# A change to a kernel

A Trainium2 kernel in Tile. Each change is traced through the code before it is run; then its result is given, and at the end why.

## The inputs

From the reference program:

~~~python
kernel_name = 'mk_seq_postln_d1_jaxref_r8_7bf0c0'
~~~

The reference program's inputs, by name, type and shape:

~~~text
L0_attn_x: float32 [4, 1024, 128]
L0_attn_Wq: float32 [128, 128]
L0_attn_bq: float32 [128]
L0_attn_Wk: float32 [128, 128]
L0_attn_bk: float32 [128]
L0_attn_Wv: float32 [128, 128]
L0_attn_bv: float32 [128]
L0_attn_Wa: float32 [16, 128]
L0_attn_ba: float32 [16]
L0_attn_Wb: float32 [16, 128]
L0_attn_bb: float32 [16]
L0_attn_conv_q: float32 [128, 1, 4]
L0_attn_conv_k: float32 [128, 1, 4]
L0_attn_conv_v: float32 [128, 1, 4]
L0_attn_Wo: float32 [128, 128]
L0_attn_bo: float32 [128]
L0_ffn_in_proj_w: float32 [384, 128]
L0_ffn_in_proj_b: float32 [384]
L0_ffn_out_w: float32 [128, 128]
L0_ffn_out_b: float32 [128]
L0_ffn_gate_w: float32 [8, 128]
L0_ffn_gate_b: float32 [8]
L0_ffn_w1: float32 [8, 512, 128]
L0_ffn_b1: float32 [8, 512]
L0_ffn_w2: float32 [8, 128, 512]
L0_ffn_b2: float32 [8, 128]
L0_ffn_ln1_g: float32 [128]
L0_ffn_ln1_b: float32 [128]
L0_ffn_ln2_g: float32 [128]
L0_ffn_ln2_b: float32 [128]
~~~

## The kernel

This version passes the check below. Parts that the changes do not touch are left out, as marked.

~~~python
from contextlib import ExitStack
import concourse.bass as bass
import concourse.tile as tile
from concourse import mybir
from concourse._compat import with_exitstack
from concourse.masks import make_identity
F32 = mybir.dt.float32
I32 = mybir.dt.int32
U32 = mybir.dt.uint32
AF = mybir.ActivationFunctionType
ALU = mybir.AluOpType
AX = mybir.AxisListType
ADD, SUB, MUL = ALU.add, ALU.subtract, ALU.mult
P = 128
B, N, C = 4, 1024, 128
H, DH = 16, 8
HD = DH // 2
KC = 4
T = 128
NCHUNK = N // T
J = 8
NB = T // J
# ... lines 23 to 36 stand in the diff
    return j * (j + 1) // 2
@with_exitstack
def delta_moe_kernel(ctx: ExitStack, tc: tile.TileContext, d: dict, out: bass.AP):
    nc = tc.nc
    const = ctx.enter_context(tc.tile_pool(name="const", bufs=1))
    pa = ctx.enter_context(tc.tile_pool(name="pa", bufs=1))
    pr = ctx.enter_context(tc.tile_pool(name="pr", bufs=1))
    pl = ctx.enter_context(tc.tile_pool(name="pl", bufs=1))
    psum = ctx.enter_context(
        tc.tile_pool(name="psum", bufs=2, space=bass.MemoryType.PSUM)
    )
    dram = ctx.enter_context(
# ... lines 49 to 55 stand in the diff
    make_identity(nc, ident)
    wqkv = ct([P, 3, C], "wqkv")
    nc.sync.dma_start(wqkv, d["wqkvT"])
    bqkv = ct([P, 3], "bqkv")
    nc.sync.dma_start(bqkv, d["bqkv"])
    cw = ct([P, 3, KC], "cw")
    nc.sync.dma_start(cw, d["cw"])
    wab0 = ct([P, 2, H], "wab0")
    nc.sync.dma_start(wab0, d["wabT"])
    bab = ct([P, 2], "bab")
    nc.sync.dma_start(bab, d["bab"])
    diag = ct([P, 3, KC, P], "diag")
    for i in range(3):
        for j in range(KC):
            nc.vector.tensor_scalar(
                diag[:, i, j, :], ident, cw[:, i, j : j + 1], None, MUL
            )
    wab = ct([P, 2, H, 2], "wab")
    for f in range(2):
        nc.vector.tensor_copy(wab[:, :, :, f], wab0)
    eps_ln = ct([P, 4], "eps_ln")
    nc.vector.memset(eps_ln, 1e-5)
    neg_half = ct([P, 4], "neg_half")
# ... lines 79 to 85 stand in the diff
    out_w = ct([P, C], "out_w")
    gate_w = ct([P, E], "gate_w")
    gate_b = ct([P, E], "gate_b")
    rows = {}
    for name in ("ln2_g", "ln2_b"):
        rows[name] = ct([P, C], name)
    bias = ct([1, 2, C], "bias")
    ln1 = ct([P, 2], "ln1")
    before = ct([P, E, E], "before")
    def load_layer_weights():
# ... lines 96 to 99 left out
        nc.sync.dma_start(gate_w, d["gate_wT"])
        nc.sync.dma_start(gate_b, d["gate_b"].partition_broadcast(P))
        for name, t in rows.items():
            nc.sync.dma_start(t, d[name].partition_broadcast(P))
# ... lines 104 to 110 stand in the diff
    head_sum = ct([P, H, 2], "head_sum")
    nc.gpsimd.memset(head_sum, 1.0)
    nc.gpsimd.affine_select(
        out=head_sum,
# ... lines 115 to 130 left out
    half_sum = ct([P, 2, H, 2], "half_sum")
# ... lines 132 to 134 left out
    spread = ct([P, B, 2, H, DH], "spread")
# ... lines 136 to 147 left out
        nc.tensor.matmul(ps, lhsT=spread[:, b, 0], rhs=t, start=True, stop=True)
    earlier = ct([P, P], "earlier")
# ... lines 150 to 157 left out
        channel_multiplier=-1,
    )
    all_ones = ct([P, P], "all_ones")
    nc.vector.memset(all_ones, 1.0)
# ... lines 162 to 169 stand in the diff
        t = dram.tile([NT * P, C], F32, tag=f"sorted{n}", name=f"sorted{n}", bufs=1)
        sorted_rows.append(t)
    def clear_sorted():
        zero = work("zero")[:, 0 : 4 * C]
        nc.vector.memset(zero, 0.0)
        for t in sorted_rows:
            for i in range(0, NT, 4):
                m = min(4, NT - i)
                nc.sync.dma_start(
                    t[i * P : (i + m) * P].rearrange("(i p) c -> p i c", p=P),
# ... lines 180 to 234 stand in the diff
        return t[:, None, :].to_broadcast([P, m, t.shape[-1]])
# ... lines 236 to 242 stand in the diff
        ys = []
        for i in range(3):
            ps = psum.tile([P, B, T], F32, tag="pa", name=f"ps_c{c}_{i}")
            for j in range(KC):
# ... lines 247 to 253 left out
            y = pa.tile([P, B, T], F32, tag="conv", name=f"conv{c}_{i}", bufs=4)
            ys.append(y)
            nc.scalar.activation(y, ps, AF.Silu)
            if i < 2:
                sq = pa.tile([P, B, T], F32, tag="conv", name=f"sq{c}_{i}", bufs=4)
                nc.scalar.activation(sq, y, AF.Square)
                for b in range(B):
                    nc.tensor.matmul(
                        ps_n[:, i, b : b + 1],
                        lhsT=sq[:, b, :],
                        rhs=all_ones[:, 0:1],
                        start=True,
                        stop=True,
                    )
        rn = pr.tile([P, 2 * B], F32, tag="rn", name=f"rn{c}", bufs=2)
        nc.vector.tensor_copy(rn, ps_n.rearrange("p i b -> p (i b)"))
# ... lines 270 to 278 stand in the diff
                dt[:, :, j, 0 : j + 1],
                dt[:, :, j - 1, 0 : j + 1],
                av[:, :, j : j + 1].to_broadcast([P, NB, j + 1]),
                MUL,
            )
        nb = pr.tile([P, NB, J], F32, tag="nb", name=f"nb{c}")
        gp.tensor_scalar(nb, bb.rearrange("p (n j) -> p n j", j=J), -1.0, None, MUL)
        nbg = pr.tile([P, NB, J], F32, tag="nbg", name=f"nbg{c}")
        gp.tensor_tensor(nbg, nb, dt[:, :, :, 0], MUL)
        coef = pr.tile([P, NB, PAIRS], F32, tag="coef", name=f"coef{c}")
        for j in range(1, J):
            gp.tensor_tensor(
                coef[:, :, pair(j, 0) : pair(j, j)],
                dt[:, :, j, 1 : j + 1],
                nb[:, :, j : j + 1].to_broadcast([P, NB, j]),
                MUL,
            )
        def normalised(out, i, name):
            ps = psum.tile([P, B, T], F32, tag="pa", name=f"ps_{name}{c}")
            for b in range(B):
                nc.tensor.matmul(
                    ps[:, b, :],
                    lhsT=rn[:, i * B + b : i * B + b + 1].to_broadcast([P, P]),
                    rhs=ident,
                    start=True,
                    stop=True,
                )
            nc.vector.tensor_tensor(out, ps, ys[i], MUL)
        def spread_by(out, t, y, name):
            ps = psum.tile([P, B, T], F32, tag="pa", name=f"ps_{name}{c}")
            for b in range(B):
                spread_heads(ps[:, b, :], b, t)
            nc.vector.tensor_tensor(out, ps, y, MUL)
        def flat(t):
# ... lines 313 to 322 stand in the diff
        spread_by(x[:, 1], bb, ys[2], "b")
        kd = pa.tile([P, B, T], F32, tag="kd", name=f"kd{c}")
        spread_by(kd, dt[:, :, J - 1, 1 : J + 1], k, "last")
        leave(1, kd)
        kv = k.rearrange("p b (n j) -> p (b n) j", j=J)
        ps = psum.tile([P, NB * PAIRS], F32, tag="pa", name=f"ps_kk{c}")
        for g in range(2):
            kk = work(f"kk{c}_{g}")[:, 0 : BN // 2 * PAIRS]
            kk = kk.rearrange("p (n q) -> p n q", q=PAIRS)
            cut = slice(g * BN // 2, (g + 1) * BN // 2)
            for j in range(1, J):
                gp.tensor_tensor(
                    kk[:, :, pair(j, 0) : pair(j, j)],
                    kv[:, cut, 0:j],
                    kv[:, cut, j : j + 1].to_broadcast([P, BN // 2, j]),
                    MUL,
                )
            for m in range(2):
                b = 2 * g + m
                nc.tensor.matmul(
                    ps[32 * b : 32 * b + 32, :],
                    lhsT=head_sum,
                    rhs=kk[:, m * NB : (m + 1) * NB, :],
# ... lines 346 to 349 left out
        nc.vector.tensor_tensor(nl, ps, nl, MUL)
        nlc = pa.tile([P, B, NB * PAIRS], F32, tag="nlc", name=f"nlc{c}")
        for b in range(B):
            ps = psum.tile([P, NB * PAIRS], F32, tag="pa", name=f"ps_nl{c}_{b}")
            spread_heads(ps, b, nl)
            nc.scalar.copy(nlc[:, b, :], ps)
        nlv = nlc.rearrange("p b (n q) -> p (b n) q", q=PAIRS)
        xv = x.rearrange("p x b (n j) -> p x (b n) j", j=J)
        for j in range(1, J):
            t = work(f"row{c}_{j}")[:, 0 : 2 * BN * (j + 1)]
            t = t.rearrange("p (x n i) -> p x n i", x=2, i=j + 1)
            nc.scalar.copy(t[:, :, :, j], xv[:, :, :, j])
            gp.tensor_tensor(
                t[:, :, :, 0:j],
                xv[:, :, :, 0:j],
                nlv[:, None, :, pair(j, 0) : pair(j, j)].to_broadcast([P, 2, BN, j]),
# ... lines 366 to 371 stand in the diff
            return bounce[i].rearrange("b (h e) t -> (b h) e t", e=n)
        ks = pr.tile([P, DH, T], F32, tag="kd_r", name=f"kd_r{c}", bufs=2)
        for f in range(2):
            nc.sync.dma_start(ks[f::2], rows_of(1, DH))
        w = work(f"w{c}")[:, 0 : DH * T].rearrange("p (e t) -> p e t", e=DH)
        for f in range(2):
            nc.sync.dma_start(w[f::2], rows_of(2, DH))
        u0 = pr.tile([P, HD, T], F32, tag="u0", name=f"u0_{c}", bufs=2)
        nc.sync.dma_start(u0, rows_of(3, HD))
        wt = []
        for g in range(2):
            t = pr.tile([P, T // 2, DH], F32, tag="wt", name=f"wt{c}_{g}", bufs=3)
# ... lines 384 to 396 stand in the diff
        su_back = dram.tile([B, P, NB * DH + T], F32, tag="su_back", name=f"su_back{c}")
# ... lines 398 to 404 stand in the diff
                        z1[:, m, :, :, DH], u0[:, :, (n + m) * J : (n + m + 1) * J]
                    )
            here = ring[:, n % (2 * RING), :]
            s = here[:, 0 : HD * DH].rearrange("p (d e) -> p d e", e=DH)
            u = here[:, HD * DH :].rearrange("p (d j) -> p d j", j=J)
            cut = slice(n * J, (n + 1) * J)
            here_cut = slice(n % HALF * J, (n % HALF + 1) * J)
            z1n = z1[:, n % SUBB]
            nc.vector.tensor_tensor(
                z1n[:, :, :, 0:DH],
                s[:, :, None, :].to_broadcast([P, HD, J, DH]),
                wt[n // HALF][:, None, here_cut, :].to_broadcast([P, HD, J, DH]),
                MUL,
            )
            nc.vector.tensor_reduce(u, z1n, AX.X, ADD)
            final = c == NCHUNK - 1 and n == NB - 1
            if not final:
                p3 = pr.tile(
                    [P, HD, DH, J + 1], F32, tag="p3", name=f"p3_{c}_{n}", bufs=2
# ... lines 424 to 427 left out
                nc.vector.tensor_tensor(
                    p3[:, :, :, 0:J],
                    u[:, :, None, :].to_broadcast([P, HD, DH, J]),
                    ks[:, None, :, cut].to_broadcast([P, HD, DH, J]),
                    MUL,
                )
                nc.vector.tensor_reduce(
                    ring[:, (n + 1) % (2 * RING), 0 : HD * DH].rearrange(
# ... lines 436 to 438 left out
                    AX.X,
                    ADD,
                )
            if n % RING == RING - 1:
                m = n + 1 - RING
                su = ring[:, m % (2 * RING) : m % (2 * RING) + RING]
                nc.scalar.copy(
# ... lines 446 to 448 left out
                    su[:, :, 0 : HD * DH].rearrange("p n (d e) -> p n d e", e=DH),
                )
                nc.scalar.copy(
                    su_out[
                        :, :, NB * DH + m * J : NB * DH + (m + RING) * J
                    ].rearrange("p d (n j) -> p n d j", j=J),
                    su[:, :, HD * DH :].rearrange("p n (d j) -> p n d j", j=J),
                )
# ... lines 457 to 467 stand in the diff
        nc.sync.dma_start(sc, su_back[:, :, 0 : NB * DH].rearrange("b c t -> c b t"))
        k = pr.tile([P, HD, T], F32, tag="k_r", name=f"k_r{c}")
        nc.sync.dma_start(k, bounce[0].rearrange("b (h e) t -> (b h) e t", e=HD))
# ... lines 471 to 480 stand in the diff
                    t[:, :, row_of(j) - r0 : row_of(j + 1) - r0],
                    uv[:, :, 0 : j + 1],
# ... lines 483 to 489 stand in the diff
                    lhsT=head_sum,
                    rhs=t[:, b * NB : (b + 1) * NB],
                    start=True,
                    stop=True,
                )
            for j in js:
                nc.vector.tensor_tensor(
                    qu[:, :, row_of(j) : row_of(j + 1)],
                    ps[:, :, row_of(j) - r0 : row_of(j + 1) - r0],
# ... lines 499 to 508 stand in the diff
                sc[:, b]
                .rearrange("p (n e) -> p n e", e=DH)[:, :, :, None]
                .to_broadcast([P, NB, DH, J]),
                gv[:, b, :, None, :].to_broadcast([P, NB, DH, J]),
                MUL,
            )
            for f in range(2):
                nc.tensor.matmul(
                    ps_o[32 * b : 32 * b + 32],
                    lhsT=half_sum[:, f],
                    rhs=t[:, :, f * HD : (f + 1) * HD, :],
                    start=(f == 0),
                    stop=(f == 1),
                )
        o = pr.tile([P, HD, T], F32, tag="o", name=f"o{c}")
# ... lines 524 to 530 stand in the diff
                kv[:, :, :, 0 : j + 1],
                qu[:, :, None, row_of(j) : row_of(j + 1)].to_broadcast(
                    [P, NB, HD, j + 1]
                ),
                MUL,
            )
            nc.vector.tensor_reduce(ov[:, :, :, j], t, AX.X, ADD)
        nc.vector.tensor_tensor(ov, ps_o, ov, ADD)
        back = dram.tile([B, P, T], F32, tag="back", name=f"back{c}")
        nc.sync.dma_start(back.rearrange("b (h e) t -> (b h) e t", e=HD), o)
        outs[c] = back
    def tile2k(name, tag="tmp", bufs=3):
# ... lines 543 to 558 stand in the diff
                y[:, s, :],
                r[:, s, :],
                AF.Identity,
                bias=nm[:, s : s + 1],
                scale=rs[:, s : s + 1],
            )
    def row(t):
        return t[:, None, :].to_broadcast([P, B, C])
    def transposed(t, y, c, name, gain=None):
        ps = psum.tile([P, B, P], F32, tag="pc", name=f"ps_{name}{c}")
        for s in range(B):
            nc.tensor.transpose(ps[:, s, :], t[:, s, :], ident)
        if gain is None:
            nc.scalar.copy(y, ps)
        else:
            nc.scalar.activation(
                y, ps, AF.Identity, bias=gain[:, 1:2], scale=gain[:, 0:1]
            )
    routed = {}
    def attend(c):
# ... lines 579 to 585 stand in the diff
        r1 = tile2k(f"r1_{c}")
        ps = psum.tile([P, B, C], F32, tag="pc", name=f"ps_y{c}")
        for b in range(B):
            nc.tensor.matmul(
                ps[:, b, :], lhsT=all_ones[0:1, :], rhs=bias[:, 0], start=True, stop=False
            )
            nc.tensor.matmul(
# ... lines 593 to 599 stand in the diff
        x1Tf = x1T.rearrange("p s t -> p (s t)")
        def projected(i):
            ps = psum.tile([P, B, T], F32, tag="pc", name=f"ps_qkv{c}_{i}")
            nc.tensor.matmul(
                ps,
                lhsT=in_w[:, i * C : (i + 1) * C],
# ... lines 606 to 611 left out
        for i in (1, 2):
            t = tile2k(f"kv{c}_{i}", "kv", 2)
            nc.scalar.activation(t, projected(i), AF.Identity, bias=in_b[:, i : i + 1])
            kv.append(t)
        ps_q = projected(0)
        ps = psum.tile([P, B, T // 2], F32, tag="pc", name=f"ps_sc{c}")
        for s in range(B):
            prod = tile2k(f"prod{c}_{s}", "prod", 3)
            nc.vector.scalar_tensor_tensor(
                prod,
                ps_q[:, s : s + 1, :].to_broadcast([P, B, T]),
                in_b[:, 0:1],
                kv[0],
                ADD,
                MUL,
            )
            for f in range(2):
                nc.tensor.matmul(
                    ps[32 * s : 32 * s + 32],
                    lhsT=half_sum[:, f],
                    rhs=prod[:, :, f * T // 2 : (f + 1) * T // 2],
# ... lines 633 to 635 left out
        mx = small([P, T // 2], f"mx{c}")
        nc.vector.tensor_reduce(mx, ps.rearrange("p s t -> p t s"), AX.X, ALU.max)
        sc = small([P, B, T // 2], f"sc{c}")
        nc.vector.tensor_tensor(
            sc, ps, mx[:, None, :].to_broadcast([P, B, T // 2]), SUB
        )
        nc.scalar.activation(sc, sc, AF.Exp, scale=float(DH) ** -0.5)
        den = small([P, T // 2], f"den{c}")
        nc.vector.tensor_reduce(den, sc.rearrange("p s t -> p t s"), AX.X, ADD)
        nc.vector.reciprocal(den, den)
        nc.vector.tensor_tensor(
            sc, sc, den[:, None, :].to_broadcast([P, B, T // 2]), MUL
        )
        ps_ao = psum.tile([P, B, C], F32, tag="pc", name=f"ps_ao{c}")
        for s in range(B):
            ps = psum.tile([P, B, T], F32, tag="pc", name=f"ps_a{c}_{s}")
# ... lines 652 to 659 left out
            cx = tile2k(f"cx{c}_{s}", "prod", 3)
            nc.vector.tensor_tensor(cx, ps, kv[1], MUL)
            nc.tensor.matmul(
                ps_ao[:, s, :],
                lhsT=all_ones[0:1, :],
                rhs=bias[:, 1],
# ... lines 666 to 668 left out
            for o in range(B):
# ... lines 670 to 672 left out
                    rhs=out_w,
                    start=False,
                    stop=(o == B - 1),
# ... lines 676 to 684 stand in the diff
        for s in range(B):
            nc.tensor.matmul(
                ps[:, s, :], lhsT=x2T[:, s, :], rhs=gate_w, start=True, stop=True
            )
        pb = small([P, B, E], f"pb{c}")
        nc.vector.tensor_tensor(
            pb, ps, gate_b[:, None, :].to_broadcast([P, B, E]), ADD
        )
        g4 = small([P, B], f"gm{c}")
        nc.vector.tensor_reduce(g4, pb, AX.X, ALU.max)
        nc.vector.tensor_tensor(pb, pb, g4[:, :, None].to_broadcast([P, B, E]), SUB)
        nc.scalar.activation(pb, pb, AF.Exp)
        g5 = small([P, B], f"gs{c}")
        nc.vector.tensor_reduce(g5, pb, AX.X, ADD)
        nc.vector.reciprocal(g5, g5)
        nc.vector.tensor_tensor(pb, pb, g5[:, :, None].to_broadcast([P, B, E]), MUL)
        gt_ = small([P, B, E, E], f"gt{c}")
        eq = small([P, B, E, E], f"eq{c}")
        other = pb[:, :, None, :].to_broadcast([P, B, E, E])
        own = pb[:, :, :, None].to_broadcast([P, B, E, E])
        nc.vector.tensor_tensor(gt_, other, own, ALU.is_gt)
        nc.vector.tensor_tensor(eq, other, own, ALU.is_equal)
        nc.vector.tensor_tensor(
            eq, eq, before[:, None, :, :].to_broadcast([P, B, E, E]), MUL
        )
# ... lines 710 to 716 stand in the diff
        nc.vector.tensor_tensor(best[:, 1], mask, best[:, 0], SUB)
        cb = small([P, B, E], f"cb{c}")
        nc.vector.tensor_tensor(cb, mask, pb, MUL)
        g6 = small([P, B], f"gd{c}")
# ... lines 721 to 819 stand in the diff
                AF.Identity,
# ... lines 821 to 839 stand in the diff
                        lhsT=w1[:, f * P : (f + 1) * P],
                        rhs=xlT[:, i, :],
# ... lines 842 to 910 stand in the diff
    def at(n):
        return i["attn_" + n]
    def ff(n):
        return i["ffn_" + n]
    def heads(v):
        return np.tile(np.repeat(v, 2), B)
    a = {
        "x": at("x"),
        "wqkvT": np.stack([at(n).T for n in ("Wq", "Wk", "Wv")], 1),
        "bqkv": np.stack([at(n) for n in ("bq", "bk", "bv")], 1),
        "cw": np.stack([at(n)[:, 0, :] for n in ("conv_q", "conv_k", "conv_v")], 1),
        "wabT": np.stack([at("Wa").T, at("Wb").T], 1),
        "bab": np.stack([heads(at("ba")), heads(at("bb"))], 1),
        "woT": at("Wo").T,
        "in_wT": ff("in_proj_w").T,
        "in_bT": ff("in_proj_b").reshape(3, C).T,
        "out_wT": ff("out_w").T,
        "gate_wT": ff("gate_w").T,
        "wp": np.concatenate(
            [
                ff("w1").transpose(0, 2, 1),
                ff("w2")
                .transpose(0, 2, 1)
                .reshape(E, NF, P, C)
# ... lines 935 to 944 stand in the diff
    }
    for n in ("gate_b", "ln2_g", "ln2_b"):
        a[n] = ff(n)
    return {n: np.ascontiguousarray(v) for n, v in a.items()}
def kernel(**inputs):
# ... lines 950 to 958 left out
    out = nc.dram_tensor("out", (B, N, C), F32, kind="ExternalOutput").ap()
# ... lines 960 to 963 left out
~~~

## The check

Each version is built for the chip and then run in the instruction-level simulator with its race detector on. The run must end, and the outputs must be finite and agree with the reference within bounds. A version can fail by a data race, a semaphore race, a deadlock, NaN or inf, wrong values, a read of memory that it has not written, or a refusal by the build. The simulator fills memory that was never written with NaN and refuses most reads of bytes that still belong to an earlier tile. Tile gives a tile its slot at its first write; tiles of one tag take their slots in the order in which the code first writes them, while other ready work may be reordered; a deadlock over slots is found when the kernel is built.

## Change 1, to the kernel above

~~~diff
--- before.py
+++ after.py
@@ -23,14 +23,16 @@
 BN = B * NB
 PAIRS = J * (J - 1) // 2
 ROWS = PAIRS + J
-SUBB = 4
+SUBB = 2
 HALF = NB // 2
 RING = 4
 E, F = 8, 512
 NF = F // P
-NT = 2 * B * T // P + E - 1
+GROUP = 2
+NT = 2 * B * T * GROUP // P + E - 1
+STEPS = B * T * GROUP // P
 Q = 4
-WP = F + NF * C + NF
+WP = F + NF * C + NF + 1
 def pair(j, i):
     return j * (j - 1) // 2 + i
 def row_of(j):
@@ -49,7 +51,9 @@
         tc.tile_pool(name="bounce", bufs=2, space=bass.MemoryType.DRAM)
     )
     def work(name):
-        return pr.tile([P, 1536], F32, tag="work", name=name, bufs=3)
+        return pr.tile([P, DH * T], F32, tag="work", name=name, bufs=2)
+    def out_work(name):
+        return pr.tile([P, DH * T], F32, tag="out_work", name=name, bufs=2)
     def ct(shape, name):
         return const.tile(shape, F32, tag=name, name=name)
     ident = ct([P, P], "ident")
@@ -79,7 +83,6 @@
     nc.vector.memset(neg_half, -0.5)
     half = ct([P, 2 * B], "half")
     nc.vector.memset(half, 0.5)
-    b2 = ct([E, C], "b2")
     wo = ct([P, C], "wo")
     in_w = ct([P, 3 * C], "in_w")
     in_b = ct([P, 3], "in_b")
@@ -104,7 +107,6 @@
         nc.sync.dma_start(bias[:, 0, :], d["bo"])
         nc.sync.dma_start(bias[:, 1, :], d["out_b"])
         nc.sync.dma_start(ln1, d["ln1"])
-        nc.sync.dma_start(b2, d["b2"])
         nc.gpsimd.memset(before, 0.0)
         for e in range(1, E):
             nc.gpsimd.memset(before[:, e, 0:e], 1.0)
@@ -162,8 +164,8 @@
     count = ct([P, NT], "count")
     for i in range(NT):
         nc.vector.memset(count[:, i : i + 1], float(i))
-    steps = ct([P, Q], "steps")
-    for i in range(Q):
+    steps = ct([P, STEPS], "steps")
+    for i in range(STEPS):
         nc.vector.memset(steps[:, i : i + 1], float(i * P))
     sorted_rows = []
     for n in range(2):
@@ -180,55 +182,75 @@
                     zero[:, 0 : m * C].rearrange("p (i c) -> p i c", c=C),
                 )
     decay = []
-    for n in range(2):
+    for n in range(3):
         t = ct([P, NB, J, J + 1], f"decay{n}")
         nc.gpsimd.memset(t, 0.0)
         for j in range(J):
             nc.gpsimd.memset(t[:, :, j, j + 1], 1.0)
         decay.append(t)
-    zs, gates = {}, {}
+    zs, gates, ends = {}, {}, [None]
     def project(c):
-        xt = pa.tile([P, B, C], F32, tag="xt", name=f"xt{c}", bufs=2)
+        xt = pa.tile([P, B, C], F32, tag="xt", name=f"xt{c}", bufs=1)
+        n = T if c < NCHUNK - 1 else T - 1
         nc.sync.dma_start(
-            xt, d["x"][:, c * T : (c + 1) * T, :].rearrange("b t c -> t b c")
+            xt[0:n], d["x"][:, c * T + 1 : c * T + 1 + n, :].rearrange("b t c -> t b c")
         )
         ps = psum.tile([P, B, T], F32, tag="pa", name=f"ps_xT{c}")
         for b in range(B):
-            nc.tensor.transpose(ps[:, b, :], xt[:, b, :], ident)
+            nc.tensor.transpose(ps[:, b, 0:n], xt[0:n, b, :], ident[0:n, 0:n])
         xT = pa.tile([P, B, T], F32, tag="xT", name=f"xT{c}")
-        nc.scalar.copy(xT, ps)
-        z = pa.tile([P, 3, B, T + 3], F32, tag="z", name=f"z{c}", bufs=2)
-        zs[c] = z
-        for i in range(3):
-            ps = psum.tile([P, B, T], F32, tag="pa", name=f"ps_z{c}_{i}")
-            nc.tensor.matmul(ps, lhsT=wqkv[:, i, :], rhs=xT, start=True, stop=True)
-            nc.scalar.activation(
-                z[:, i, :, 2 : T + 2], ps, AF.Silu, bias=bqkv[:, i : i + 1]
-            )
+        nc.scalar.copy(xT[:, :, 0:n], ps[:, :, 0:n])
+        z = pa.tile([P, 3, B, T + 3], F32, tag="z", name=f"z{c}", bufs=1)
+        g = pr.tile([P, 2, T + 1], F32, tag="gates", name=f"gates{c}", bufs=2)
         zf = z.rearrange("p i b t -> p (i b) t")
+        def gates_of(xT, col, n, name):
+            ps = psum.tile([P, 2, T], F32, tag="pa", name=f"ps_g{name}")
+            for b in range(B):
+                for i in range(2):
+                    nc.tensor.matmul(
+                        ps[32 * b : 32 * b + 32, i, 0:n],
+                        lhsT=wab[:, i, :, :],
+                        rhs=xT[:, b, 0:n],
+                        start=True,
+                        stop=True,
+                    )
+            for i in range(2):
+                nc.scalar.activation(
+                    g[:, i, col : col + n],
+                    ps[:, i, 0:n],
+                    AF.Sigmoid,
+                    bias=bab[:, i : i + 1],
+                )
+        def z_of(xT, col, n, name):
+            for i in range(3):
+                ps = psum.tile([P, B, n], F32, tag="pa", name=f"ps_z{name}_{i}")
+                nc.tensor.matmul(
+                    ps, lhsT=wqkv[:, i, :], rhs=xT[:, :, 0:n], start=True, stop=True
+                )
+                nc.scalar.activation(
+                    z[:, i, :, col : col + n], ps, AF.Silu, bias=bqkv[:, i : i + 1]
+                )
         if c == 0:
-            nc.gpsimd.memset(zf[:, :, 0:2], 0.0)
+            x0 = pa.tile([B, C], F32, tag="x0", name="x0")
+            nc.sync.dma_start(x0, d["x"][:, 0, :])
+            ps = psum.tile([P, B], F32, tag="pa", name="ps_x0")
+            nc.tensor.transpose(ps, x0, ident[0:B, 0:B])
+            x0T = pa.tile([P, B, 1], F32, tag="x0T", name="x0T")
+            nc.vector.tensor_copy(x0T[:, :, 0], ps)
+            nc.vector.memset(zf[:, :, 0:2], 0.0)
+            z_of(x0T, 2, 1, "first")
+            gates_of(x0T, 0, 1, "first")
         else:
-            before_z = zs[c - 1].rearrange("p i b t -> p (i b) t")
-            nc.gpsimd.tensor_copy(zf[:, :, 0:2], before_z[:, :, T : T + 2])
-            nc.gpsimd.tensor_copy(before_z[:, :, T + 2 : T + 3], zf[:, :, 2:3])
+            nc.gpsimd.tensor_copy(zf[:, :, 0:3], ends[0])
+            nc.gpsimd.tensor_copy(g[:, :, 0], gates[c - 1][:, :, T])
+        z_of(xT, 3, n, c)
+        gates_of(xT, 1, n, c)
         if c == NCHUNK - 1:
             nc.gpsimd.memset(zf[:, :, T + 2 : T + 3], 0.0)
-        ps = psum.tile([P, 2, T], F32, tag="pa", name=f"ps_g{c}")
-        for b in range(B):
-            for i in range(2):
-                nc.tensor.matmul(
-                    ps[32 * b : 32 * b + 32, i, :],
-                    lhsT=wab[:, i, :, :],
-                    rhs=xT[:, b, :],
-                    start=True,
-                    stop=True,
-                )
-        g = pr.tile([P, 2, T], F32, tag="gates", name=f"gates{c}", bufs=2)
-        for i in range(2):
-            nc.scalar.activation(
-                g[:, i, :], ps[:, i, :], AF.Sigmoid, bias=bab[:, i : i + 1]
-            )
+        else:
+            ends[0] = pa.tile([P, 3 * B, 3], F32, tag="z_ends", name=f"z_ends{c}")
+            nc.gpsimd.tensor_copy(ends[0], zf[:, :, T : T + 3])
+        zs[c] = z
         gates[c] = g
     pre = {}
     def over(t, m):
@@ -236,7 +258,7 @@
     def prepare(c):
         gp = nc.gpsimd
         z = zs.pop(c)
-        bounce = dram.tile([4, B, P, T], F32, tag="bounce", name=f"bounce{c}", bufs=3)
+        bounce = dram.tile([6, B, P, T], F32, tag="bounce", name=f"bounce{c}", bufs=3)
         def leave(i, t):
             nc.sync.dma_start(bounce[i].rearrange("b c t -> c b t"), t)
         ps_n = psum.tile([P, 2, B], F32, tag="pa", name=f"ps_n{c}")
@@ -270,9 +292,9 @@
         gp.tensor_tensor(rn, rn, half, ALU.pow)
         nc.vector.tensor_scalar(rn, rn, 1e-6, None, ADD)
         nc.vector.reciprocal(rn, rn)
-        a, bb = gates[c][:, 0, :], gates.pop(c)[:, 1, :]
+        a, bb = gates[c][:, 0, 0:T], gates[c][:, 1, 0:T]
         av = a.rearrange("p (n j) -> p n j", j=J)
-        dt = decay[c % 2]
+        dt = decay[c % 3]
         gp.tensor_copy(dt[:, :, 0, 0], av[:, :, 0])
         for j in range(1, J):
             gp.tensor_tensor(
@@ -313,10 +335,6 @@
             return t.rearrange("p n j -> p (n j)")
         k = pa.tile([P, B, T], F32, tag="k", name=f"k{c}")
         normalised(k, 1, "rk")
-        q = pa.tile([P, B, T], F32, tag="q", name=f"q{c}", bufs=2)
-        normalised(q, 0, "rq")
-        qg = pa.tile([P, B, T], F32, tag="qg", name=f"qg{c}", bufs=2)
-        spread_by(qg, dt[:, :, :, 0], q, "g")
         leave(0, k)
         x = pa.tile([P, 2, B, T], F32, tag="x", name=f"x{c}")
         spread_by(x[:, 0], flat(nbg), k, "nbg")
@@ -366,6 +384,12 @@
                 MUL,
             )
             nc.vector.tensor_reduce(xv[:, :, :, j], t, AX.X, ADD)
+        q = pa.tile([P, B, T], F32, tag="q", name=f"q{c}")
+        normalised(q, 0, "rq")
+        leave(4, q)
+        qg = pa.tile([P, B, T], F32, tag="qg", name=f"qg{c}")
+        spread_by(qg, dt[:, :, :, 0], q, "g")
+        leave(5, qg)
         leave(2, x[:, 0])
         leave(3, x[:, 1])
         def rows_of(i, n):
@@ -384,13 +408,13 @@
             cut = slice(g * T // 2, (g + 1) * T // 2)
             nc.scalar.copy(t.rearrange("p t e -> p e t"), w[:, :, cut])
             wt.append(t)
-        pre[c] = (dt, bounce, q, qg, ks, u0, wt)
+        pre[c] = (dt, bounce, ks, u0, wt)
     ring = psum.tile(
         [P, 2 * RING, HD * DH + HD * J], F32, tag="su", name="su", bufs=1
     )
     found = {}
     def recur(c):
-        dt, bounce, q, qg, ks, u0, wt = pre.pop(c)
+        dt, bounce, ks, u0, wt = pre.pop(c)
         if c == 0:
             nc.vector.memset(ring[:, 0, 0 : HD * DH], 0.0)
         su_out = pr.tile([P, HD, NB * DH + T], F32, tag="su_out", name=f"su_out{c}")
@@ -398,7 +422,7 @@
         for n in range(NB):
             if n % SUBB == 0:
                 z1 = pr.tile(
-                    [P, SUBB, HD, J, DH + 1], F32, tag="z1", name=f"z1_{c}_{n}", bufs=2
+                    [P, SUBB, HD, J, DH + 1], F32, tag="z1", name=f"z1_{c}_{n}", bufs=3
                 )
                 for m in range(SUBB):
                     nc.scalar.copy(
@@ -457,11 +481,15 @@
         nc.sync.dma_start(
             su_back.rearrange("b (h d) t -> (b h) d t", d=HD), su_out
         )
-        found[c] = (dt, bounce, q, qg, su_back)
+        found[c] = (dt, bounce, su_back)
     outs = {}
     def output(c):
         gp = nc.gpsimd
-        dt, bounce, q, qg, su_back = found.pop(c)
+        dt, bounce, su_back = found.pop(c)
+        q = pr.tile([P, B, T], F32, tag="q_r", name=f"q_r{c}")
+        nc.sync.dma_start(q, bounce[4].rearrange("b c t -> c b t"))
+        qg = pr.tile([P, B, T], F32, tag="qg_r", name=f"qg_r{c}")
+        nc.sync.dma_start(qg, bounce[5].rearrange("b c t -> c b t"))
         uc = pr.tile([P, B, T], F32, tag="uc", name=f"uc{c}")
         nc.sync.dma_start(uc, su_back[:, :, NB * DH :].rearrange("b c t -> c b t"))
         sc = pr.tile([P, B, NB * DH], F32, tag="sc_", name=f"s_c{c}")
@@ -471,10 +499,10 @@
         qv = q.rearrange("p b (n j) -> p (b n) j", j=J)
         uv = uc.rearrange("p b (n j) -> p (b n) j", j=J)
         qu = pr.tile([P, NB, ROWS], F32, tag="qu", name=f"qu{c}")
-        for js in ((0, 1, 2, 3, 4, 5), (6, 7)):
+        for js in ((0, 1, 2, 3, 4), (5, 6), (7,)):
             r0 = row_of(js[0])
             w = row_of(js[-1] + 1) - r0
-            t = work(f"qu{c}_{r0}")[:, 0 : BN * w]
+            t = out_work(f"qu{c}_{r0}")[:, 0 : BN * w]
             t = t.rearrange("p (n w) -> p n w", w=w)
             for j in js:
                 gp.tensor_tensor(
@@ -483,7 +511,7 @@
                     qv[:, :, j : j + 1].to_broadcast([P, BN, j + 1]),
                     MUL,
                 )
-            ps = psum.tile([P, NB, w], F32, tag="pa", name=f"ps_qu{c}_{r0}")
+            ps = psum.tile([P, NB, w], F32, tag="po", name=f"ps_qu{c}_{r0}", bufs=1)
             for b in range(B):
                 nc.tensor.matmul(
                     ps[32 * b : 32 * b + 32],
@@ -499,10 +527,10 @@
                     dt[:, :, j, 1 : j + 2],
                     MUL,
                 )
-        ps_o = psum.tile([P, NB, HD, J], F32, tag="pa", name=f"ps_o{c}")
+        ps_o = psum.tile([P, NB, HD, J], F32, tag="po", name=f"ps_o{c}", bufs=1)
         gv = qg.rearrange("p b (n j) -> p b n j", j=J)
         for b in range(B):
-            t = work(f"so{c}_{b}")[:, 0 : NB * DH * J]
+            t = out_work(f"so{c}_{b}")[:, 0 : NB * DH * J]
             t = t.rearrange("p (n e j) -> p n e j", e=DH, j=J)
             gp.tensor_tensor(
                 t,
@@ -524,7 +552,7 @@
         ov = o.rearrange("p e (n j) -> p n e j", j=J)
         kv = k.rearrange("p e (n j) -> p n e j", j=J)
         for j in range(J):
-            t = work(f"o{c}_{j}")[:, 0 : NB * HD * (j + 1)]
+            t = out_work(f"o{c}_{j}")[:, 0 : NB * HD * (j + 1)]
             t = t.rearrange("p (n e w) -> p n e w", n=NB, w=j + 1)
             gp.tensor_tensor(
                 t,
@@ -543,16 +571,16 @@
         return pl.tile([P, B, C], F32, tag=tag, name=name, bufs=bufs)
     def small(shape, name, bufs=1):
         return pl.tile(shape, F32, tag=name.rstrip("0123456789"), name=name, bufs=bufs)
-    def layernorm(r, y):
-        st = small([P, B, 6], "ln_st", 2)
-        mv = small([P, B, 2], "ln_mv", 2)
+    def layernorm(r, y, of="ln"):
+        st = small([P, B, 6], f"{of}_st", 2)
+        mv = small([P, B, 2], f"{of}_mv", 2)
         for s in range(B):
             nc.vector.bn_stats(st[:, s, :], r[:, s, :])
             nc.vector.bn_aggr(mv[:, s, :], st[:, s, :])
-        rs = small([P, B], "ln_rs", 2)
+        rs = small([P, B], f"{of}_rs", 2)
         nc.gpsimd.tensor_tensor(rs, mv[:, :, 1], eps_ln, ADD)
         nc.gpsimd.tensor_tensor(rs, rs, neg_half, ALU.pow)
-        nm = small([P, B], "ln_nm", 2)
+        nm = small([P, B], f"{of}_nm", 2)
         nc.vector.scalar_tensor_tensor(nm, mv[:, :, 0], -1.0, rs, MUL, MUL)
         for s in range(B):
             nc.scalar.activation(
@@ -579,7 +607,7 @@
         gp = nc.gpsimd
         oc = tile2k(f"oc{c}")
         nc.sync.dma_start(oc, outs.pop(c).rearrange("b c t -> c b t"))
-        xt = pa.tile([P, B, C], F32, tag="xt", name=f"xt_again{c}", bufs=2)
+        xt = pa.tile([P, B, C], F32, tag="xta", name=f"xt_again{c}", bufs=1)
         nc.sync.dma_start(
             xt, d["x"][:, c * T : (c + 1) * T, :].rearrange("b t c -> t b c")
         )
@@ -593,7 +621,7 @@
                 ps[:, b, :], lhsT=oc[:, b, :], rhs=wo, start=False, stop=True
             )
         nc.vector.tensor_tensor(r1, ps, xt, ADD)
-        x1 = tile2k(f"x1_{c}", "x1", 2)
+        x1 = tile2k(f"x1_{c}", "x1", 1)
         layernorm(r1, x1)
         x1T = tile2k(f"x1T{c}")
         transposed(x1, x1T, c, "x1T")
@@ -676,9 +704,11 @@
                 )
         r2 = tile2k(f"r2_{c}")
         nc.vector.tensor_tensor(r2, ps_ao, x1, ADD)
-        x2 = tile2k(f"x2_{c}", "x2", 2)
+        x2 = tile2k(f"x2_{c}", "x2", 3)
         layernorm(r2, x2)
         gp.tensor_tensor(x1, x1, row(rows["ln2_b"]), ADD)
+        x1_kept = dram.tile([P, B, C], F32, tag="x1_kept", name=f"x1_kept{c}", bufs=4)
+        nc.sync.dma_start(x1_kept, x1)
         x2T = tile2k(f"x2T{c}")
         transposed(x2, x2T, c, "x2T", ln1)
         ps = psum.tile([P, B, E], F32, tag="pc", name=f"ps_gate{c}")
@@ -710,7 +740,7 @@
         nc.vector.tensor_tensor(gt_, gt_, eq, ADD)
         place = small([P, B, E], f"place{c}")
         nc.vector.tensor_reduce(place, gt_, AX.X, ADD)
-        best = small([P, 2, B, E], f"best{c}")
+        best = small([P, 2, B, E], f"best{c}", 3)
         nc.vector.tensor_scalar(best[:, 0], place, 0.5, None, ALU.is_lt)
         mask = small([P, B, E], f"mask{c}")
         nc.vector.tensor_scalar(mask, place, 1.5, None, ALU.is_lt)
@@ -721,99 +751,99 @@
         nc.vector.tensor_reduce(g6, cb, AX.X, ADD)
         nc.vector.reciprocal(g6, g6)
         nc.vector.tensor_tensor(cb, cb, g6[:, :, None].to_broadcast([P, B, E]), MUL)
-        def pick(out, t, name):
-            chosen = small([P, 2, B, E], f"{name}{c}")
-            nc.vector.tensor_tensor(
-                chosen, best, t[:, None, :, :].to_broadcast([P, 2, B, E]), MUL
-            )
-            nc.vector.tensor_reduce(out, chosen, AX.X, ADD)
-        g2 = small([P, 2, B], f"g2x{c}", 2)
-        pick(g2, cb, "pickg")
+        g2 = small([P, 2, B], f"g2x{c}", 4)
+        pick(best, g2, cb, f"pickg{c}")
         ps = psum.tile([P, 2, B, E], F32, tag="pc", name=f"ps_rank{c}")
         nc.tensor.matmul(ps[:, 0], lhsT=earlier, rhs=mask, start=True, stop=True)
         nc.tensor.matmul(ps[:, 1], lhsT=all_ones, rhs=mask, start=True, stop=True)
-        rank = small([P, 2, B, E], f"rank{c}")
+        rank = small([P, 2, B, E], f"rank{c}", 3)
         nc.vector.tensor_copy(rank, ps)
-        total = rank[:, 1]
-        n_e = small([P, E], f"ne{c}")
-        nc.vector.tensor_reduce(n_e, total.rearrange("p s e -> p e s"), AX.X, ADD)
-        over_ = small([P, E, Q], f"over{c}")
+        routed[c] = (x1_kept, x2, best, g2, rank)
+    def pick(best, out, t, name):
+        chosen = small([P, 2, B, E], name)
+        nc.vector.tensor_tensor(
+            chosen, best, t[:, None, :, :].to_broadcast([P, 2, B, E]), MUL
+        )
+        nc.vector.tensor_reduce(out, chosen, AX.X, ADD)
+    def experts(group):
+        gp = nc.gpsimd
+        members = [routed.pop(c) for c in group]
+        g0 = group[0]
+        nt = 2 * B * T * len(group) // P + E - 1
+        n_e = small([P, E], f"ne{g0}")
+        for i, (_, _, _, _, rank) in enumerate(members):
+            if i == 0:
+                nc.vector.tensor_reduce(
+                    n_e, rank[:, 1].rearrange("p s e -> p e s"), AX.X, ADD
+                )
+            else:
+                more = small([P, E], f"more{g0}")
+                nc.vector.tensor_reduce(
+                    more, rank[:, 1].rearrange("p s e -> p e s"), AX.X, ADD
+                )
+                nc.vector.tensor_tensor(n_e, n_e, more, ADD)
+        n_steps = B * T * len(group) // P
+        over_ = small([P, E, STEPS], f"over{g0}")[:, :, 0:n_steps]
         nc.vector.tensor_tensor(
             over_,
-            n_e[:, :, None].to_broadcast([P, E, Q]),
-            steps[:, None, :].to_broadcast([P, E, Q]),
+            n_e[:, :, None].to_broadcast([P, E, n_steps]),
+            steps[:, None, 0:n_steps].to_broadcast([P, E, n_steps]),
             ALU.is_gt,
         )
-        tiles = small([P, E], f"tiles{c}")
+        tiles = small([P, E], f"tiles{g0}")
         nc.vector.tensor_reduce(tiles, over_, AX.X, ADD)
-        ends = small([P, E], f"ends{c}")
-        nc.vector.tensor_tensor_scan(ends, all_ones[:, 0:E], tiles, 0.0, MUL, ADD)
-        first = small([P, E], f"first{c}")
-        nc.vector.tensor_tensor(first, ends, tiles, SUB)
+        ends_ = small([P, E], f"ends{g0}")
+        nc.vector.tensor_tensor_scan(ends_, all_ones[:, 0:E], tiles, 0.0, MUL, ADD)
+        first = small([P, E], f"first{g0}")
+        nc.vector.tensor_tensor(first, ends_, tiles, SUB)
         nc.vector.tensor_scalar(first, first, float(P), None, MUL)
-        where = rank[:, 0]
-        for s in range(B):
-            nc.vector.tensor_tensor(where[:, s], where[:, s], first, ADD)
-            if s < B - 1:
-                nc.vector.tensor_tensor(first, first, total[:, s], ADD)
-        rows_f = small([P, 2, B], f"rowf{c}")
-        pick(rows_f, where, "pickr")
-        rows_at = pl.tile([P, 2, B], U32, tag="rows_at", name=f"rows_at{c}", bufs=2)
-        nc.vector.tensor_copy(rows_at, rows_f)
-        past = small([1, NT, E], f"past{c}")
+        past = small([1, NT, E], f"past{g0}")[:, 0:nt]
         nc.vector.tensor_tensor(
             past,
-            ends[0:1, None, :].to_broadcast([1, NT, E]),
-            count[0:1, :, None].to_broadcast([1, NT, E]),
+            ends_[0:1, None, :].to_broadcast([1, nt, E]),
+            count[0:1, 0:nt, None].to_broadcast([1, nt, E]),
             ALU.is_le,
         )
-        own_f = small([1, NT], f"ownf{c}")
+        own_f = small([1, NT], f"ownf{g0}")[:, 0:nt]
         nc.vector.tensor_reduce(own_f, past, AX.X, ADD)
         nc.vector.tensor_scalar(own_f, own_f, float(E - 1), None, ALU.min)
-        expert_of = pl.tile([1, NT], I32, tag="expert_of", name=f"exp_of{c}", bufs=2)
-        nc.vector.tensor_copy(expert_of, own_f)
-        ps = psum.tile([E, B, P], F32, tag="pc", name=f"ps_cbT{c}")
-        for s in range(B):
-            nc.tensor.matmul(
-                ps[:, s, :], lhsT=cb[:, s, :], rhs=ident, start=True, stop=True
-            )
-        cbT = tile2k(f"cbT{c}")[0:E]
-        nc.scalar.copy(cbT, ps)
-        ps = psum.tile([P, B, C], F32, tag="pc", name=f"ps_b2{c}")
-        for s in range(B):
-            nc.tensor.matmul(
-                ps[:, s, :], lhsT=cbT[:, s, :], rhs=b2, start=True, stop=False
-            )
-            nc.tensor.matmul(
-                ps[:, s, :], lhsT=x2T[:, s, :], rhs=ident, start=False, stop=True
-            )
-        acc = tile2k(f"acc{c}", "acc", 2)
-        nc.scalar.copy(acc, ps)
-        routed[c] = (x1, x2, acc, g2, rows_at, expert_of)
-    def experts(c):
-        gp = nc.gpsimd
-        x1, x2, acc, g2, rows_at, expert_of = routed.pop(c)
-        xs = sorted_rows[c % 2]
-        for g in range(2):
+        expert_of = pl.tile([1, NT], I32, tag="expert_of", name=f"exp_of{g0}", bufs=2)
+        nc.vector.tensor_copy(expert_of[:, 0:nt], own_f)
+        xs = sorted_rows[groups.index(group) % 2]
+        rows_of_ = []
+        for i, (_, x2, best, _, rank) in enumerate(members):
+            where = rank[:, 0]
             for s in range(B):
-                gp.indirect_dma_start(
-                    xs[:, :],
-                    bass.IndirectOffsetOnAxis(ap=rows_at[:, g, s : s + 1], axis=0),
-                    x2[:, s, :],
-                    None,
-                )
-        ys = dram.tile([NT * P, C], F32, tag="ys", name=f"ys{c}")
-        for i0 in range(0, NT, Q):
-            m = min(Q, NT - i0)
+                nc.vector.tensor_tensor(where[:, s], where[:, s], first, ADD)
+                if i < len(group) - 1 or s < B - 1:
+                    nc.vector.tensor_tensor(first, first, rank[:, 1, s], ADD)
+            rows_f = small([P, 2, B], f"rowf{g0}")
+            pick(best, rows_f, where, f"pickr{g0}")
+            rows_at = pl.tile(
+                [P, 2, B], U32, tag="rows_at", name=f"rows_at{g0}_{i}", bufs=4
+            )
+            nc.vector.tensor_copy(rows_at, rows_f)
+            rows_of_.append(rows_at)
+            for g in range(2):
+                for s in range(B):
+                    gp.indirect_dma_start(
+                        xs[:, :],
+                        bass.IndirectOffsetOnAxis(ap=rows_at[:, g, s : s + 1], axis=0),
+                        x2[:, s, :],
+                        None,
+                    )
+        ys = dram.tile([NT * P, C], F32, tag="ys", name=f"ys{g0}")
+        for i0 in range(0, nt, Q):
+            m = min(Q, nt - i0)
             part = slice(i0 * P, (i0 + m) * P)
-            xl = tile2k(f"xl{c}_{i0}", "xl", 3)
+            xl = tile2k(f"xl{g0}_{i0}", "xl", 2)
             nc.sync.dma_start(
                 xl[:, 0:m], xs[part].rearrange("(i p) c -> p i c", p=P)
             )
-            ps = psum.tile([P, Q, P], F32, tag="ph", name=f"ps_xl{c}_{i0}")
+            ps = psum.tile([P, Q, P], F32, tag="ph", name=f"ps_xl{g0}_{i0}", bufs=1)
             for i in range(m):
                 nc.tensor.transpose(ps[:, i, :], xl[:, i, :], ident)
-            xlT = tile2k(f"xlT{c}_{i0}", "xlT", 2)
+            xlT = tile2k(f"xlT{g0}_{i0}", "xlT", 2)
             nc.scalar.activation(
                 xlT[:, 0:m],
                 ps[:, 0:m],
@@ -821,19 +851,23 @@
                 bias=ln1[:, 1:2],
                 scale=ln1[:, 0:1],
             )
-            ps_y = psum.tile([P, Q, C], F32, tag="pm", name=f"ps_m{c}_{i0}", bufs=1)
+            ps_y = psum.tile([P, Q, C], F32, tag="pm", name=f"ps_m{g0}_{i0}", bufs=1)
             for i in range(m):
                 e = nc.sync.value_load(
                     expert_of[0:1, i0 + i : i0 + i + 1], min_val=0, max_val=E - 1
                 )
-                w = pl.tile([P, WP], F32, tag="w_e", name=f"w{c}_{i0 + i}", bufs=3)
+                w = pl.tile([P, WP], F32, tag="w_e", name=f"w{g0}_{i0 + i}", bufs=3)
                 nc.sync.dma_start(
                     w, d["wp"][bass.ds(e, 1)].rearrange("o p f -> (o p) f")
                 )
                 w1 = w[:, 0:F]
                 w2 = w[:, F : F + NF * C].rearrange("p (f c) -> p f c", f=NF)
-                b1 = w[:, F + NF * C : WP]
-                ps = psum.tile([P, NF, P], F32, tag="ph", name=f"ps_h{c}_{i0 + i}")
+                b1 = w[:, F + NF * C : F + NF * C + NF]
+                xb = small([P, P], f"xb{g0}_{i0 + i}".replace("_", "0"), 2)
+                nc.vector.tensor_scalar(xb, xlT[:, i, :], w[:, WP - 1 : WP], None, ADD)
+                ps = psum.tile(
+                    [P, NF, P], F32, tag="ph", name=f"ps_h{g0}_{i0 + i}", bufs=1
+                )
                 for f in range(NF):
                     nc.tensor.matmul(
                         ps[:, f, :],
@@ -842,69 +876,78 @@
                         start=True,
                         stop=True,
                     )
-                h = pl.tile([P, NF, P], F32, tag="h", name=f"h{c}_{i0 + i}", bufs=3)
+                h = pl.tile([P, NF, P], F32, tag="h", name=f"h{g0}_{i0 + i}", bufs=2)
                 for f in range(NF):
                     nc.scalar.activation(
                         h[:, f, :], ps[:, f, :], AF.Relu, bias=b1[:, f : f + 1]
                     )
+                nc.tensor.matmul(
+                    ps_y[:, i, :], lhsT=xb, rhs=ident, start=True, stop=False
+                )
                 for f in range(NF):
                     nc.tensor.matmul(
                         ps_y[:, i, :],
                         lhsT=h[:, f, :],
                         rhs=w2[:, f, :],
-                        start=(f == 0),
+                        start=False,
                         stop=(f == NF - 1),
                     )
-            yl = tile2k(f"yl{c}_{i0}", "xl", 3)
+            yl = tile2k(f"yl{g0}_{i0}", "yl", 2)
             nc.scalar.copy(yl[:, 0:m], ps_y[:, 0:m])
             nc.sync.dma_start(
                 ys[part].rearrange("(i p) c -> p i c", p=P), yl[:, 0:m]
             )
-        for g in range(2):
-            yg = tile2k(f"yg{c}_{g}", "xl", 3)
-            for s in range(B):
-                gp.indirect_dma_start(
-                    yg[:, s, :],
-                    None,
-                    ys[:, :],
-                    bass.IndirectOffsetOnAxis(ap=rows_at[:, g, s : s + 1], axis=0),
-                )
-                nc.vector.scalar_tensor_tensor(
-                    acc[:, s, :],
-                    yg[:, s, :],
-                    g2[:, g, s : s + 1],
-                    acc[:, s, :],
-                    MUL,
-                    ADD,
-                )
-        y = acc
-        layernorm(acc, y)
-        gp.tensor_tensor(y, y, row(rows["ln2_g"]), MUL)
-        gp.tensor_tensor(y, y, x1, ADD)
-        res = acc
-        layernorm(y, res)
-        nc.sync.dma_start(
-            out[:, c * T : (c + 1) * T, :].rearrange("b t c -> t b c"), res
-        )
+        for c, (x1_kept, _, _, g2, _), rows_at in zip(group, members, rows_of_):
+            acc = tile2k(f"acc{c}", "acc", 2)
+            for g in range(2):
+                yg = tile2k(f"yg{c}_{g}", "yg", 1)
+                for s in range(B):
+                    gp.indirect_dma_start(
+                        yg[:, s, :],
+                        None,
+                        ys[:, :],
+                        bass.IndirectOffsetOnAxis(ap=rows_at[:, g, s : s + 1], axis=0),
+                    )
+                    if g == 0:
+                        nc.vector.tensor_scalar(
+                            acc[:, s, :], yg[:, s, :], g2[:, g, s : s + 1], None, MUL
+                        )
+                    else:
+                        nc.vector.scalar_tensor_tensor(
+                            acc[:, s, :],
+                            yg[:, s, :],
+                            g2[:, g, s : s + 1],
+                            acc[:, s, :],
+                            MUL,
+                            ADD,
+                        )
+            y = acc
+            layernorm(acc, y, "le")
+            gp.tensor_tensor(y, y, row(rows["ln2_g"]), MUL)
+            x1 = tile2k(f"x1_again{c}", "x1r", 1)
+            nc.sync.dma_start(x1, x1_kept)
+            gp.tensor_tensor(y, y, x1, ADD)
+            layernorm(y, y, "le")
+            nc.sync.dma_start(
+                out[:, c * T : (c + 1) * T, :].rearrange("b t c -> t b c"), y
+            )
+    groups = [(0, 1), (2, 3), (4, 5), (6,), (7,)]
     project(0)
-    project(1)
     prepare(0)
     load_layer_weights()
     clear_sorted()
-    for c in range(NCHUNK):
-        if c + 2 < NCHUNK:
-            project(c + 2)
+    for c in range(NCHUNK + 2):
         if c + 1 < NCHUNK:
+            project(c + 1)
             prepare(c + 1)
-        if c > 0:
+        if 0 < c <= NCHUNK:
             attend(c - 1)
-        if c > 1:
-            experts(c - 2)
-        recur(c)
-        output(c)
-    attend(NCHUNK - 1)
-    for c in range(NCHUNK - 2, NCHUNK):
-        experts(c)
+        for g in groups:
+            if g[-1] + 2 == c:
+                experts(g)
+        if c < NCHUNK:
+            recur(c)
+            output(c)
 def _arrays(i):
     import numpy as np
     i = {n.removeprefix("L0_"): np.asarray(v) for n, v in i.items()}
@@ -935,10 +978,10 @@
                 .transpose(0, 2, 1, 3)
                 .reshape(E, P, NF * C),
                 ff("b1").reshape(E, NF, P).transpose(0, 2, 1),
+                ff("b2")[:, :, None],
             ],
             2,
         ),
-        "b2": ff("b2"),
         "bo": at("bo")[None],
         "out_b": ff("out_b")[None],
         "ln1": np.stack([ff("ln1_g"), ff("ln1_b")], 1),
~~~

### Trace

1. The diff in order.
   - Constants: SUBB 4→2, GROUP=2, NT 15→23, STEPS=8, WP 1028→1029.
   - `work` becomes 1024 floats × 2 bufs; new `out_work` 1024 × 2.
   - `b2` and its load go; `count` and `steps` grow; a third decay tile.
   - `project` is rewritten: x shifted by one token, tags "z", "gates", "z_ends", "x0", "x0T", one "xt".
   - `prepare`: bounce 4→6 planes, q and qg made later and sent to DRAM. `recur`: z1 3 bufs.
   - `output`: "q_r", "qg_r", `out_work`, PSUM tag "po".
   - `layernorm` takes a tag prefix. `attend`: "xta", x1 1 buf, x2 3, "x1_kept" in DRAM, best and rank 3, g2x 4.
   - `experts` works on a group: "xb", "yl", "yg", "x1r", ph 1 buf.
   - Main loop regrouped; b2 packed as the last column of `wp`.

2. Do the PSUM banks fit? Before: pa 2, pc 2, ph 2, pm 1, su 1 = 8. After: pa 2, pc 2, ph 1, pm 1, su 1, po 1 = 8. `ring` is 8×64 floats, one bank. The largest tile, `ps_o`, is 16·4·8 = 512 floats. It fits exactly.

3. Does the token shift line up? Column t of z holds token cT+t−2. `z[:, i, :, col : col + n]` with col 3 starts at token cT+1, which is what `xt[0:n]` holds. Saved columns T..T+2 are tokens (c+1)T−2..(c+1)T, the next chunk's columns 0..2. For c=0, columns 0,1 are zeroed and column 2 comes from `x0T`. For c=7, n=127, tokens 897..1023 fill columns 3..129 and column 130 is zeroed. All 131 columns are written.

4. Gates: column 0 comes from `gates[c - 1][:, :, T]`, or from x0 at c=0. Columns 1..n follow. At c=7 column T is unwritten, and only `0:T` is read. With two slots, gates c−1 and c coexist. The 127-row transpose uses `ident[0:n, 0:n]` and writes [128,127]; the copy reads `0:n`. The 4-row transpose writes [128,4]. Both match.

5. With z and z_ends at one slot, is there a cycle? project(c+1) follows prepare(c), the last reader of z. The old ends is read by `tensor_copy(zf[:, :, 0:3], ends[0])` before the new ends is written, so the slot is released by earlier work. No cycle.

6. Work sizes: kk 32·28=896, row 128·8=1024, w 1024, zero 512. Output: 64·15=960, 64·13=832, 64·8=512, so 1024, o 512. All ≤1024. w1 may hold one of two work slots while `wt1_1` waits for `wt0_0`; that release comes from recur(0), which needs no work slot, and output(0) uses `out_work`. The wait ends.

7. SUBB=2: at n=0, 2, … 14 a z1 covers m=0,1, with u0 blocks n and n+1 and `z1[:, n % SUBB]`. The last is n=15, slice 1. Correct.

8. q and qg go out through `leave(4, q)` and `leave(5, qg)` before output(c) loads planes 4 and 5 in the same layout. conv0 lives longer, but every conv tile is freed within the same prepare.

9. Group lifetimes: attend(0), (1), (2) run at c=1, 2, 3 and experts((0,1)) at c=3, so x2, best and rank need three slots and have three. At c=5 the live set is 2, 3, 4. experts((6,)) runs at c=8 and experts((7,)) at c=9, the last trip.

10. Routing: n_e ≤1024, so eight steps count up to eight tiles. Tiles ≤ floor((2048+1016)/128)=23 for a pair, floor(2040/128)=15 for one. `first` gains rank[:,1,s] across both members, so row ranges are disjoint. Padding rows of `sorted` were cleared, or hold older finite rows.

11. In single groups, ys rows past 15·128 are not written, while the gather names `ys[:, :]`. The indices stay below the written rows, so the rows actually fetched are all written. How a checker treats the full operand is not shown; this is a small residual risk.

12. Arithmetic: `xb` adds b2 per channel partition, and `lhsT=xb, rhs=ident` gives x+b2 by token. It has start=True; the w2 matmuls follow with start=False, and each i finishes before the next. The gates in cb sum to 1, so the weighted sum equals the old x2T + b2 term plus the experts. The values hold.

13. Is SBUF space enough? Estimate near the limit, so added in bytes per partition, tiles padded to 32 B. const: ident 512, wqkv 1536, diag 6144, wab 256, wab0 128, wo 512, in_w 1536, out_w 512, gate_w and gate_b 64, rows 1024, bias 1024, before 256, head_sum and half_sum 384, spread 4096, earlier and all_ones 1024, count and steps 128, decay 3·4608=13824, bqkv, cw, bab, eps_ln, neg_half, half, in_b, ln1 288. Total 33248.

14. pa: xt, xta, xT 6144; z 6304; x0, x0T, z_ends 704; conv 8192; k, q, qg 6144; x 4096; kd 2048; nlc 7168. Total 40800. pr: work and out_work 16384; gates 2112; rn 64; nb, nbg 1024; coef 1792; kd_r 8192; u0 4096; wt 6144; su_out 4096; z1 6912; p3 2304; q_r, qg_r 4096; uc, sc_, k_r 6144; qu 2304; o 2048. Total 67712.

15. pl large: tmp 6144, x1 2048, kv 4096, prod 6144, x2 6144, xl, xlT, yl, acc 16384, yg and x1r 4096, w_e 3·4128=12384, h 4096: 61536. Small tags: mx, sc, den 1536; ln and le 768; pb, gm, gs 192; gt, eq 2048; place, mask, cb 384; best and rank 1536; gd, g2x 160; pickg, pickr 512; ne, more, tiles, ends, first, rowf 192; over 256; past 736; ownf 96; expert_of 192; rows_at 128; xb 1024: 9760. Total 71296.

16. Sum: 33248+40800+67712+71296 = 213056. The Trainium skill's SBUF page gives 224 KiB active less 16 KiB of descriptor scratch, 212992 B. The total is 64 B over. The same count for the earlier version gives 211648, which fits, so the tally agrees with a passing build. Left-out lines could only add tiles. Without padding the sum would be about 460 B less and would fit, so the margin rests on the 32 B rounding and on the page's approximate limit.

17. Weighing: data flow, slot order, PSUM and values close. The one fault found is space: decay's third tile, x1r, yl/yg, xb and tripled best/rank outweigh the savings by 1408 B, against 1344 B of room. It would be met at build, before anything runs. The forecast is a refusal for lack of SBUF space, held with limited confidence because the excess is tiny.

Verdict before the run: the build refuses it (chance of passing: 46 in 100).

### Result

The version was refused by the build.

~~~text
ValueError: Not enough space for pool "pl" with 69.625 kb per partition, max_allocated=0 in MemoryType.SB. There was 69.40625 kb per partition left
  Pool allocated at kernel.py:46
  line 1004, in kernel: delta_moe_kernel(tc, aps, out)
~~~

## Trying a fix

Steps 13 to 17 found this fault. Step 15's 71296 B is the message's 69.625 kb for pool "pl"; 69.40625 kb left is 71072 B, so 224 B are missing. "pickg" and "pickr" hold only momentary scratch; one shared tag frees 256 B without shortening any buffering across chunks.

~~~diff
--- before.py
+++ after.py
@@ -761,5 +761,5 @@
         routed[c] = (x1_kept, x2, best, g2, rank)
     def pick(best, out, t, name):
-        chosen = small([P, 2, B, E], name)
+        chosen = small([P, 2, B, E], "pick")
         nc.vector.tensor_tensor(
             chosen, best, t[:, None, :, :].to_broadcast([P, 2, B, E]), MUL
~~~

Pool "pl" should fall to 71040 B against 71072 B left, a margin of 32 B. Each `chosen` is written and read by two adjacent Vector instructions, so its single slot depends on no later work and adds no cycle. The version then goes on to checks that the refusal hid: slot waits in the regrouped loop, and the gather over `ys[:, :]` whose last rows stay unwritten in single groups. Those remain the larger risk. Chance of passing: 77 in 100.

The patched version passed the check.

The run confirms that 256 B were enough and showed no second fault; the patched version was not run on a chip. The patch cures the overflow. It gives up only the separate slots of "pickg" and "pickr": a later `chosen` waits for the earlier one's reduction, and all of these are Vector instructions. Another place to save is the second slot of "xb", 512 B.

## Why change 1 failed

The tags of a pool times their bufs, each tile rounded to 32 B, must fit what the earlier pools leave. The first half comes from the message, the rounding from the arithmetic matching it. Before the change the printed tiles took 1408 B less, which left 1184 B spare. The build refuses the failing version, so no program exists and nothing reaches a chip.

The trace in hindsight. Steps 13 to 16 decided it, and step 15's total for "pl" holds to the byte. Two figures are off. Step 16, "The total is 64 B over": the message gives 224. Step 17, "1344 B of room": with the same 160 B missing, it was 1184. The 160 B lie in left-out lines of the earlier pools or in the approximate 212992 B limit; what is printed does not tell which. The patched version keeps the full `ys[:, :]` operand and passed, so step 11's doubt did not become a failure in this check.

To carry over. When a change trades buffers among pools that nearly fill SBUF, sum every tag times its bufs at the builder's rounding before and after, and compare the growth with the earlier version's spare bytes.
